# A change to a kernel

A Trainium2 kernel in Tile. Each change is traced through the code before it is run; then its result is given, and at the end why.

## The inputs

The reference program's inputs, by name, type and shape:

~~~text
x: float32 [4096, 512]
adj: int32 [4096, 4096]
L0_gnn_WQ: float32 [512, 512]
L0_gnn_WK: float32 [512, 512]
L0_gnn_WV: float32 [512, 512]
L0_gnn_we: float32 [1, 64]
L0_gnn_be: float32 [1]
L1_gnn_W_self: float32 [512, 512]
L1_gnn_b_self: float32 [512]
L1_gnn_W_nb: float32 [512, 512]
L1_gnn_b_nb: float32 [512]
L1_gnn_W_comb: float32 [1024, 512]
L1_gnn_b_comb: float32 [512]
~~~

## The kernel

This version passes the check below. Parts that the changes do not touch are left out, as marked.

~~~python
from contextlib import ExitStack
import concourse.bass as bass
import concourse.tile as tile
from concourse import mybir
from concourse.bass import ds, ts
from concourse.masks import make_identity
from concourse._compat import with_exitstack
F32 = mybir.dt.float32
BF16 = mybir.dt.bfloat16
I32 = mybir.dt.int32
AF = mybir.ActivationFunctionType
ALU = mybir.AluOpType
AX = mybir.AxisListType
PSUM = bass.MemoryType.PSUM
DRAM = bass.MemoryType.DRAM
P = 128
D = 512
NC = D // P
H = 8
HD = D // H
# ... lines 21 to 25 left out
    st = pool.tile([P, n, 6], F32, tag="ln_st", name="ln_st")
# ... lines 27 to 69 left out
):
    nc = tc.nc
    N = x.shape[0]
    KT = N // P
    TB = 4
# ... lines 75 to 81 left out
    QCH = 1024
    dram = ctx.enter_context(tc.tile_pool(name="dram", bufs=1, space=DRAM))
# ... lines 84 to 94 left out
    with ExitStack() as l0:
# ... lines 96 to 99 left out
        with ExitStack() as pa:
            wp = pa.enter_context(tc.tile_pool(name="w", bufs=1))
            ap = pa.enter_context(tc.tile_pool(name="a", bufs=2))
            pst = pa.enter_context(tc.tile_pool(name="pst", bufs=2, space=PSUM))
            psm = pa.enter_context(tc.tile_pool(name="psm", bufs=4, space=PSUM))
# ... lines 105 to 126 left out
            for b in range(NB):
# ... lines 128 to 140 left out
                for w_s, isq in ((wq_s, True), (wk_s, False)):
                    for e in range(NC):
                        pm = psm.tile([P, TB * P], F32, tag="pm", name="pm")
# ... lines 144 to 166 left out
                for t in range(TB):
                    pm = psm.tile([P, H, HD], F32, tag="pm", name="pv")
# ... lines 169 to 196 left out
        with ExitStack() as pb:
            bp = pb.enter_context(tc.tile_pool(name="b", bufs=2))
            b3 = pb.enter_context(tc.tile_pool(name="b3", bufs=3))
# ... lines 200 to 202 left out
            def load_tile(g, qt):
# ... lines 204 to 208 left out
                for j in range(N // QCH):
                    at = b3.tile([P, QCH], I32, tag="adj", name="adj")
# ... lines 211 to 235 left out
            def scores(u, j):
                g, qt, pr = u["at"]
                for s in range(2):
                    pss = ps_s.tile([P, CH], F32, tag=f"ps{s}", name=f"ps{s}")
                    u["ps"][s] = pss
                    nc.tensor.matmul(
                        pss,
                        u["qT"][s * HD : (s + 1) * HD, pr, :],
                        kT[s * HD : (s + 1) * HD, pr, ts(j, CH)],
                        start=True,
                        stop=True,
                    )
                for s in range(2):
                    h = 4 * g + 2 * pr + s
                    nc.scalar.activation(
                        u["S"][s][:, ts(j, CH)],
                        u["ps"][s],
                        AF.Identity,
                        bias=e_all[:, qt, h : h + 1],
                        scale=HD**-0.5,
                    )
# ... lines 257 to 283 left out
            def values(u, k, hT):
                g, qt, pr = u["at"]
# ... lines 286 to 314 left out
            for ti in range(len(tiles) + 1):
                for pr in range(2):
# ... lines 317 to 347 left out
                    if prev is not None:
                        values(prev, NK - 1, hT)
                        pg, pqt, ppr = prev["at"]
                        if (pg, pqt) == (0, KT - 1):
# ... lines 352 to 354 left out
                    if u is not None:
# ... lines 356 to 358 left out
                        if pr == 0:
                            if g == 0:
                                mask_out(qt, am)
                        if pr == 0 and ti + 1 < len(tiles):
                            loaded = load_tile(*tiles[ti + 1])
                    prev = u
    with ExitStack() as l1:
        rp = l1.enter_context(tc.tile_pool(name="l1res", bufs=1))
        rdeg = rp.tile([P, KT], F32, tag="rdeg", name="rdeg")
        nc.vector.tensor_reduce(rdeg, deg, AX.X, ALU.add)
# ... lines 369 to 372 left out
        with ExitStack() as pf:
            fp = pf.enter_context(tc.tile_pool(name="fold", bufs=1))
            pst = pf.enter_context(tc.tile_pool(name="pst1", bufs=2, space=PSUM))
            psm = pf.enter_context(tc.tile_pool(name="psm1", bufs=4, space=PSUM))
            wS = fp.tile([P, NC, D], F32, tag="wS", name="wS")
            wN = fp.tile([P, NC, D], F32, tag="wN", name="wN")
            bb = fp.tile([P, D], F32, tag="bb", name="bb")
            nc.sync.dma_start(bb, bcomb.rearrange("(o d) -> o d", o=1).to_broadcast([P, D]))
            with tc.tile_pool(name="foldtmp", bufs=1) as ft:
                for k, (wT, bias, dst) in enumerate(((wselfT, bself, wS), (wnbT, bnb, wN))):
                    wt = ft.tile([P, NC, D], F32, tag="wt", name="wt")
                    nc.sync.dma_start(wt, wT.rearrange("(c p) f -> p c f", p=P))
                    wc = ft.tile([P, NC, D], F32, tag="wc", name="wc")
                    nc.sync.dma_start(wc, wcomb[ts(k, D), :].rearrange("(c p) f -> p c f", p=P))
# ... lines 387 to 391 left out
                    for i in range(NC):
                        pm = psm.tile([P, D], F32, tag="pm", name="pmw")
                        for c in range(NC):
                            nc.tensor.matmul(
                                pm, wt[:, c, ts(i, P)], wc[:, c, :],
                                start=(c == 0), stop=(c == NC - 1),
                            )
                        nc.scalar.copy(dst[:, i, :], pm)
                    pm = psm.tile([P, D], F32, tag="pm", name="pmb")
                    for c in range(NC):
                        nc.tensor.matmul(
                            pm, bw[:, c, :], wc[:, c, :], start=(c == 0), stop=(c == NC - 1)
                        )
                    nc.vector.tensor_tensor(bb, pm, bb, ALU.add)
            fq = pf.enter_context(tc.tile_pool(name="f2", bufs=2))
            for qt in range(KT):
# ... lines 408 to 414 left out
                hT = fq.tile([P, NC, P], F32, tag="hT", name="hT1")
                nc.scalar.activation(hT, pt, AF.Relu)
                pg = psm.tile([P, D], F32, tag="pm", name="pg")
                pr_ = psm.tile([P, D], F32, tag="pm", name="pr")
                for dst, w in ((pg, wN), (pr_, wS)):
# ... lines 420 to 423 left out
                split3(nc, fq, pg, Gs[:, qt, 0, :], Gs[:, qt, 1, :], Gs[:, qt, 2, :], [P, D])
                nc.vector.tensor_tensor(R[:, qt, :], pr_, bb, ALU.add)
        with ExitStack() as pc:
            cp = pc.enter_context(tc.tile_pool(name="c", bufs=3))
            psc = pc.enter_context(tc.tile_pool(name="psc", bufs=2, space=PSUM))
            for qt in range(KT):
                mT = cp.tile([P, KT, P], BF16, tag="mT1", name="mT1")
                nc.sync.dma_start(mT, mT_d[qt])
                x1 = cp.tile([P, D], F32, tag="x1", name="x1")
                nc.sync.dma_start(x1, x1_d[ts(qt, P), :])
# ... lines 434 to 440 left out
                y = cp.tile([P, D], F32, tag="y", name="y")
                nc.vector.scalar_tensor_tensor(
                    y, pa_, rdeg[:, qt : qt + 1], R[:, qt, :], ALU.mult, ALU.add
                )
                nc.vector.scalar_tensor_tensor(y, y, 0.0, x1, ALU.max, ALU.add)
                nc.gpsimd.dma_start(out[ts(qt, P), :], y)
SEG = 256
NPL = 4096 // SEG
# ... lines 449 to 456 left out
ROW = D + META
M_X = ROW
ROWX = ROW + D
VKX = D + ROWX
CAPS = (24, 15, 14, 13, 12, 12, 12, 11, 11, 11, 10, 10, 10, 10, 9, 9,
        9, 9, 9, 8, 8, 8, 8, 8, 7, 7, 7, 7, 6, 6, 6, 5)
# ... lines 463 to 469 stand in the diff
def stats_of(nc, pool, x, mv):
    st = pool.tile([P, 6], F32, tag="st_s", name="st_s")
    nc.vector.bn_stats(st, x)
    nc.vector.bn_aggr(mv, st)
def newton(nc, pool, v, r, n, steps):
    c = pool.tile([P, n], F32, tag="nw_c", name="nw_c")
    for _ in range(steps):
        nc.vector.tensor_tensor(c, r, r, ALU.mult)
        nc.vector.tensor_tensor(c, c, v, ALU.mult)
        nc.vector.tensor_scalar(c, c, -0.5, 1.5, ALU.mult, ALU.add)
        nc.vector.tensor_tensor(r, r, c, ALU.mult)
@with_exitstack
def sparse_path(
    ctx, tc, x, adj, wqT, wkT, wvT, we, be, wselfT, bself, wnbT, bnb, wcomb, bcomb, out
):
    nc = tc.nc
    N = x.shape[0]
    KT = N // P
    TB = 2
    NB = KT // TB
    dram = ctx.enter_context(tc.tile_pool(name="sdram", bufs=1, space=DRAM))
    K_d = dram.tile([N + P, VKX], F32, tag="K_d", name="K_d")
    G_d = dram.tile([N + P, D], F32, tag="G_d", name="G_d")
    W_d = dram.tile([N, SEG], F32, tag="W_d", name="W_d")
    X1_d = dram.tile([N, 2, D], F32, tag="X1_d", name="X1_d")
    cp = ctx.enter_context(tc.tile_pool(name="sconst", bufs=1))
    ident = cp.tile([P, P], F32, tag="sid", name="sid")
    make_identity(nc, ident)
    identb = cp.tile([P, P], BF16, tag="sidb", name="sidb")
    beb = cp.tile([P, 1], F32, tag="sbe", name="sbe")
    hio = cp.tile([P, H], F32, tag="hio", name="hio")
    nc.gpsimd.iota(hio, [[1, H]], base=0, channel_multiplier=0, allow_small_or_imprecise_dtypes=True)
    ones = cp.tile([P, P], F32, tag="s1", name="s1")
    nc.vector.memset(ones, 1.0)
    flags = cp.tile([P, KT], F32, tag="flags", name="flags")
    nc.vector.memset(flags, 0.0)
    nfl = [0]
    def flag_col():
        nfl[0] += 1
        return flags[:, nfl[0] - 1 : nfl[0]]
    perm = cp.tile([P, KT], I32, tag="perm", name="perm")
    sidx = cp.tile([P, KT, LIST], I32, tag="sidx", name="sidx")
    smeta = cp.tile([P, KT, 8], F32, tag="smeta", name="smeta")
    cnts = cp.tile([P, KT], F32, tag="cnts", name="cnts")
    bb = cp.tile([P, D], F32, tag="sbb", name="sbb")
    wp = ctx.enter_context(tc.tile_pool(name="sw", bufs=1))
# ... lines 516 to 527 stand in the diff
        nc.sync.dma_start(t, w.rearrange("(c p) f -> p c f", p=P))
        ws[name] = t
    def project(dst, h, w):
        for c in range(NC):
            nc.tensor.matmul(dst, h[:, c, :], w[:, c, :], start=(c == 0), stop=(c == NC - 1))
    with ExitStack() as pa:
        pa.enter_context(tc.manual_schedule())
        lp = pa.enter_context(tc.tile_pool(name="sl", bufs=1))
        li = pa.enter_context(ExitStack())
        ap = li.enter_context(tc.tile_pool(name="sa", bufs=2))
        l3 = pa.enter_context(ExitStack())
        a3 = l3.enter_context(tc.tile_pool(name="sa3", bufs=4))
        pst = pa.enter_context(tc.tile_pool(name="spst", bufs=2, space=PSUM))
        psm = pa.enter_context(tc.tile_pool(name="spsm", bufs=4, space=PSUM))
        psw = pa.enter_context(tc.tile_pool(name="spsw", bufs=2, space=PSUM))
        XB = 4
        st = [dict() for _ in range(KT)]
# ... lines 545 to 547 left out
            st[t]["x"] = xt
        def load_adj(t):
            halves = []
            for j in range(2):
                k = (2 * t + j) % 7
# ... lines 553 to 559 stand in the diff
        def no_self(t):
            j, c = divmod(t * P, N // 2)
            blk = st[t]["adj"][j][:, c : c + P]
            st[t]["own"] = ap.tile([P, P], I32, tag="own", name="own", bufs=3)
            nc.gpsimd.affine_select(
# ... lines 565 to 567 left out
            nc.gpsimd.affine_select(
                out=blk, in_=blk, pattern=[[1, P]], compare_op=ALU.not_equal, fill=0,
# ... lines 570 to 572 left out
        bcs = [cp.tile([P, NC], F32, tag=f"bc{k}", name="bc") for k in range(2)]
# ... lines 574 to 584 left out
        for s in range(NPL):
            nc.vector.tensor_scalar(planes[:, s, :], ident, float(2 ** (s + 8)), None, ALU.mult)
        meta = lp.tile([P, KT, META], F32, tag="meta", name="meta")
        nc.gpsimd.memset(meta, 0.0)
        jrow = lp.tile([P, SEG], BF16, tag="jrow", name="jrow")
        nc.gpsimd.iota(jrow, [[1, SEG]], base=0, channel_multiplier=0, allow_small_or_imprecise_dtypes=True)
# ... lines 591 to 606 left out
        def pads():
            for c in range(0, VKX, D):
                w = min(D, VKX - c)
                nc.gpsimd.dma_start(K_d[N : N + P, c : c + w], zero[:, 0:w])
            nc.gpsimd.dma_start(G_d[N : N + P, :], zero)
        def tables():
            nc.gpsimd.iota(
                slot0, [[P, KT]], base=-N, channel_multiplier=1,
# ... lines 615 to 617 left out
            nc.gpsimd.affine_select(
                out=tri, in_=tri, pattern=[[1, P]], compare_op=ALU.is_gt, fill=0.0,
# ... lines 620 to 632 left out
        def masks(t, j):
            mk = ap.tile([P, N // 2], BF16, tag="mkt", name="mkt", bufs=4)
# ... lines 635 to 638 left out
            st[t].setdefault("mk", []).append(mk)
# ... lines 640 to 645 left out
        def pack(t):
            pw = psw.tile([P, SEG], F32, tag="pw", name="pw")
            nc.tensor.matmul(pw, identb, jrow, start=True, stop=False)
            for s in range(NPL):
                j, i = divmod(s, NPL // 2)
                nc.tensor.matmul(
                    pw, planes[:, s, :], st[t]["mk"][j][:, ts(i, SEG)],
# ... lines 653 to 655 left out
        def stats(t):
# ... lines 657 to 661 left out
        def deviations(t):
# ... lines 663 to 665 left out
            g = ap.tile([P, XB], I32, tag="rs_h", name="rs_h")
            nc.vector.tensor_scalar(g, v.bitcast(I32), 1, None, ALU.logical_shift_right)
            rs = meta[:, t : t + XB, M_LN]
            nc.vector.tensor_scalar(rs.bitcast(I32), g, -1.0, float(MAGIC), ALU.mult, ALU.add)
            newton(nc, ap, v, rs, XB, 3)
            nc.vector.scalar_tensor_tensor(
                meta[:, t : t + XB, M_LN + 1], mv[:, :, 0], -1.0, rs, ALU.mult, ALU.mult
# ... lines 673 to 699 left out
            pv = ps.tile([P, D], F32, tag="pm", name="pv")
# ... lines 701 to 703 left out
            vs = pool.tile([P, D], F32, tag="gs", name="vs")
# ... lines 705 to 722 left out
        def decode(t0, n):
# ... lines 724 to 731 left out
            nc.vector.tensor_scalar(jf, ji, float(1 - 127 * SEG), None, ALU.add)
# ... lines 733 to 736 left out
            pb = lp.tile([P, NBM * LIST], I32, tag="d_pb", name="d_pb")[:, :W]
            yield
            for l in range(LEV):
                nc.vector.tensor_scalar(pb, wf.bitcast(I32), 0x7F800000, None, ALU.bitwise_and)
                nc.vector.scalar_tensor_tensor(
                    cand[:, :, l, :], pb.rearrange("p (t l) -> p t l", l=LIST),
                    float(SEG) / 2**23, jf.rearrange("p (t l) -> p t l", l=LIST),
                    ALU.mult, ALU.add,
# ... lines 745 to 748 left out
            nc.vector.tensor_reduce(f, wf, AX.X, ALU.max)
            nc.vector.tensor_scalar(f, f, 256.0, None, ALU.mult)
# ... lines 751 to 760 left out
            nc.vector.tensor_scalar(cf, cf, 0.0, None, ALU.is_gt)
            mt = meta[:, t0 : t0 + n, :]
            nc.vector.tensor_reduce(
                mt[:, :, M_DEG], cand.rearrange("p t l k -> p t (l k)"), AX.X, ALU.add
# ... lines 765 to 767 left out
            nc.vector.tensor_scalar(z, lf, 0.0, float(N + 1), ALU.is_le, ALU.mult)
# ... lines 769 to 777 left out
            nc.vector.tensor_tensor(mt[:, :, M_RD + 1], rd, sf, ALU.mult)
            yield
            yield
            nc.gpsimd.tensor_tensor(mt[:, :, 0], slot0[:, t0 : t0 + n], sf, ALU.mult)
            nc.gpsimd.tensor_scalar(mt[:, :, 0], mt[:, :, 0], float(N), None, ALU.add)
            pen = mt[:, :, M_PEN : M_PEN + LIST]
            nc.gpsimd.tensor_scalar(pen, mt[:, :, 0:LIST], float(N), NEG, ALU.is_ge, ALU.mult)
            nc.gpsimd.tensor_scalar(pen, pen, beb, None, ALU.add)
            nc.gpsimd.dma_start(
                K_d[ds(t0 * P, n * P), 2 * D : D + ROW].rearrange("(t p) f -> p t f", p=P), mt
            )
        def on(step, t, *args):
            if 0 <= t < KT:
                step(t, *args)
        for t in range(XB):
            stats(t)
# ... lines 794 to 796 left out
        for t in range(XB, 2 * XB - 1):
            stats(t)
        decoding = None
        def decode_some(n):
            for _ in range(n):
                next(decoding, None)
        FROM_X = KT // 2
        for t in range(KT):
            on(load_x, t + 2 * XB)
            on(load_adj, t + 2)
# ... lines 807 to 810 left out
            on(no_self, t + 1)
            on(masks, t, 0)
            on(turned_copy, t)
            on(masks, t, 1)
            on(of_self, t)
            on(norm, t + 1)
            on(keys_out, t - 1)
            if t - 1 in EARLY_V:
                values_out(t - 1, st[t - 1]["pv"], ap, nc.gpsimd)
            on(words_out, t - 2)
            on(pack, t - 1)
            on(keys, t)
            if t in EARLY_V:
                st[t]["pv"] = values(t, psm)
            on(turned, t + 1)
# ... lines 826 to 829 left out
            on(words_top, t - 2)
            on(stats, t + 2 * XB - 1)
            if t % XB == 0 and t + XB < KT:
                deviations(t + XB)
            if t - 1 in BATCHES[1:]:
                if decoding:
                    decode_some(99)
                k = BATCHES.index(t - 1)
                decoding = decode(BATCHES[k - 1], BATCHES[k] - BATCHES[k - 1])
            if decoding:
                decode_some(2 if t < 28 else 4)
        load_w("wq", wqT, "w_a")
        for b in range(4):
            n = (KT - FROM_X) * P // 4
# ... lines 844 to 854 stand in the diff
            for t in late_v[:n]:
                values_out(t, values(t, psm), fo, nc.scalar)
            del late_v[:n]
        rk = pa.enter_context(tc.tile_pool(name="srk", bufs=1))
        one = rk.tile([P, BINS * KT], F32, tag="r_one", name="r_one")
# ... lines 860 to 862 left out
        rank = rk.tile([P, KT], I32, tag="rank", name="rank")
        nc.vector.tensor_scalar(rank, degc, float(BINS - 1), None, ALU.min)
# ... lines 865 to 873 left out
        pts = [psm.tile([P, HF], F32, tag="pm", name="r_pt") for k in range(2)]
        for k in range(2):
            nc.tensor.matmul(pts[k], onesb, ohf[:, ts(k, HF)], start=True, stop=True)
            nc.scalar.copy(tot[:, ts(k, HF)], pts[k])
        pps = [psm.tile([P, HF], F32, tag="pm", name="r_pp") for k in range(2)]
# ... lines 879 to 886 left out
        nc.vector.tensor_tensor_scan(
            acc[:, 1:], one[:, 1:], tot[:, : BINS * KT - 1], 0.0, ALU.mult, ALU.add
# ... lines 889 to 891 left out
        more_values(4)
        nc.vector.tensor_tensor(acc, acc, ohf, ALU.mult)
        nc.vector.tensor_reduce(
            degc, acc.rearrange("p (b t) -> p t b", b=BINS), AX.X, ALU.add
        )
        nc.vector.tensor_copy(rank, degc)
        ri = rk.tile([P, 2, KT], I32, tag="r_i", name="r_i")
# ... lines 899 to 917 left out
        nc.vector.tensor_tensor(
            tk[:, :, 1, :], ohr, pio[:, 0:KT].unsqueeze(2).to_broadcast([P, KT, KT]), ALU.mult
        )
        pp = psm.tile([P, 2, KT], F32, tag="pm", name="r_pm")
        for t in range(KT):
# ... lines 923 to 929 stand in the diff
        decode_some(99)
        p0 = rk.tile([P, KT], F32, tag="r_p0", name="r_p0")
        nc.vector.tensor_copy(p0, pp[:, 0, :])
        nc.vector.scalar_tensor_tensor(perm, pp[:, 1, :], float(P), p0, ALU.mult, ALU.add)
    with ExitStack() as pb:
        gp = pb.enter_context(tc.tile_pool(name="sg", bufs=4))
        bp = pb.enter_context(tc.tile_pool(name="sb", bufs=2))
        xp = pb.enter_context(tc.tile_pool(name="sbx", bufs=8))
        psq = pb.enter_context(tc.tile_pool(name="spsq", bufs=2, space=PSUM))
        pst = pb.enter_context(tc.tile_pool(name="spst2", bufs=2, space=PSUM))
        psm = pb.enter_context(tc.tile_pool(name="spsm2", bufs=3, space=PSUM))
        psk = pb.enter_context(tc.tile_pool(name="spsk", bufs=1, space=PSUM))
        pb.enter_context(tc.manual_schedule())
        def gather(dst, src, idx, at=0):
            last[0] = nc.gpsimd.indirect_dma_start(
                out=dst, out_offset=None, in_=src,
                in_offset=bass.IndirectOffsetOnAxis(ap=idx, axis=0), element_offset=at,
            )
            if at:
                beyond.append(last[0])
# ... lines 950 to 952 left out
        def put_rows(dst, r, src):
            if puts and puts[-1] is last[0]:
                nc.gpsimd.memset(gap, 0.0)
            new = nc.gpsimd.indirect_dma_start(
                out=dst, out_offset=bass.IndirectOffsetOnAxis(ap=perm[:, r : r + 1], axis=0),
                in_=src, in_offset=None,
            )
            for old in puts:
                tc.declare_no_dep(new.ins, old.ins, reason="disjoint rows")
            puts.append(new)
            last[0] = new
        puts, last = [], [None]
        gap = cp.tile([P, 1], F32, tag="gap", name="gap")
        def transposed(src):
            pt = pst.tile([P, NC, P], F32, tag="tr", name="tr")
            for c in range(NC):
                nc.tensor.transpose(pt[:, c, :], src[:, ts(c, P)], ident)
            return pt
# ... lines 971 to 977 stand in the diff
                st[r]["own"] = own
            else:
                km = xp.tile([P, ROWX], F32, tag="km", name="km", bufs=8)
                gather(km, K_d[:, :], perm[:, r : r + 1], D)
            st[r].update(km=km, xg=km[:, M_X:ROWX])
        def lists(r):
            nc.vector.tensor_copy(sidx[:, r, :], st[r]["km"][:, D : D + LIST])
        def query_norm(r):
            s = st[r]
            nc.scalar.copy(smeta[:, r, :], s["km"][:, D + M_DEG : D + M_DEG + 8])
            s["hq"] = bp.tile([P, D], F32, tag="hn", name="hq")
            nc.scalar.activation(
                s["hq"], s["xg"], AF.Relu, bias=smeta[:, r, M_LN + 1 - M_DEG : M_LN + 2 - M_DEG],
                scale=smeta[:, r, M_LN - M_DEG : M_LN + 1 - M_DEG],
# ... lines 992 to 994 left out
        def query_copy(r):
            s = st[r]
            s["hqT"] = bp.tile([P, NC, P], F32, tag="hqT", name="hqT")
            nc.scalar.copy(s["hqT"], s["hqp"])
        def query(r):
            s = st[r]
            s["q"] = psq.tile([P, D], F32, tag="q", name="q")
            project(s["q"], s["hqT"], ws["wq"])
        def key_gathers(r):
            S = CAPS[r]
            tiles = [(st[r]["km"][:, 0:D].unsqueeze(1), 0, 1)]
            todo = []
            for g0 in range(1, S, GRP):
                g = min(GRP, S - g0)
                if r in fused:
                    kv = big[:, ds(others(r) + (g0 - 1) * 2 * D, g * 2 * D)].rearrange(
                        "p (g d) -> p g d", d=2 * D
                    )
                    for i in range(g):
                        todo.append((kv[:, i, :], K_d[:, :], sidx[:, r, g0 + i : g0 + i + 1]))
                    tiles.append((kv[:, :, D:], g0, g))
                    continue
                kg = gp.tile([P, GRP, D], F32, tag="kg", name="kg")
                for i in range(g):
                    todo.append((kg[:, i, :], K_d[:, :], sidx[:, r, g0 + i : g0 + i + 1], D))
                tiles.append((kg[:, :g, :], g0, g))
            st[r]["kg"] = tiles
            return todo
        def value_gathers(r):
            s = st[r]
            s["o"] = xp.tile([P, D], F32, tag="o", name="o", bufs=3)
            return [(s["o"][:, ts(h, HD)], V_h, s["vi"][:, h : h + 1]) for h in range(H)]
        V_h = K_d.rearrange("n (a d) -> (n a) d", d=HD)
        def own_values(r):
            s = st[r]
            s["o"] = xp.tile([P, D], F32, tag="o", name="o", bufs=3)
            if r in wide:
# ... lines 1032 to 1038 stand in the diff
                pr = bp.tile([P, GRP, D], F32, tag="pr", name="pr", bufs=1)
                nc.vector.tensor_tensor(
                    pr[:, :g, :], s["q"].unsqueeze(1).to_broadcast([P, g, D]), kk, ALU.mult
                )
                nc.vector.tensor_reduce(
# ... lines 1044 to 1049 stand in the diff
            S = CAPS[r]
            sc = s["sc"]
            idf = s["km"][:, D : D + LIST]
            pen = s["km"][:, D + M_PEN : D + M_PEN + LIST]
            nc.vector.tensor_tensor(
                sc[:, :S, :], sc[:, :S, :], pen[:, :S].unsqueeze(2).to_broadcast([P, S, H]),
                ALU.add,
            )
            m = bp.tile([P, H], F32, tag="m", name="m")
            nc.vector.tensor_reduce(
                m, sc[:, :S, :].rearrange("p s h -> p h s"), AX.X, ALU.max
            )
            nc.vector.tensor_tensor(
                sc[:, :S, :], sc[:, :S, :], m.unsqueeze(1).to_broadcast([P, S, H]), ALU.subtract
            )
            scf = sc[:, :S, :].rearrange("p s h -> p (s h)")
            if r in fused:
                best = psk.tile([P, LISTV, H], F32, tag="best", name="best")[:, :S, :]
                bf = best.rearrange("p s h -> p (s h)")
                nc.vector.tensor_scalar(bf, scf, TIE, None, ALU.is_ge)
                for k in range(1, S):
                    nc.vector.copy_predicated(
                        s["o"].rearrange("p (h d) -> p h d", h=H),
                        best[:, k, :].bitcast(I32).unsqueeze(2).to_broadcast([P, H, HD]),
                        big[:, ds(others(r) + (k - 1) * 2 * D, D)].rearrange(
                            "p (h d) -> p h d", h=H
                        ),
                    )
                nc.vector.tensor_reduce(cnts[:, r : r + 1], bf, AX.X, ALU.add)
                return
            nc.vector.tensor_scalar(scf, scf, TIE, None, ALU.is_ge)
            nc.vector.tensor_reduce(cnts[:, r : r + 1], scf, AX.X, ALU.add)
            nc.vector.tensor_tensor(
                sc[:, :S, :], sc[:, :S, :], idf[:, :S].unsqueeze(2).to_broadcast([P, S, H]),
                ALU.mult,
            )
            win = bp.tile([P, H], F32, tag="win", name="win")
            nc.vector.tensor_reduce(
                win, sc[:, :S, :].rearrange("p s h -> p h s"), AX.X, ALU.add
            )
            nc.vector.tensor_scalar(win, win, float(N - 1), float(VKX // HD), ALU.min, ALU.mult)
            vi = xp.tile([P, H], I32, tag="vi", name="vi")
            nc.vector.tensor_tensor(vi, win, hio, ALU.add)
            s["vi"] = vi
        def layer1_stats(r):
# ... lines 1095 to 1098 left out
            mv = bp.tile([P, 2], F32, tag="mv1", name="mv1")
            stats_of(nc, bp, xo, mv)
            v = bp.tile([P, 1], F32, tag="v1", name="v1")
            nc.vector.tensor_scalar(v, mv[:, 1:2], EPS, None, ALU.add)
            rs = bp.tile([P, 1], F32, tag="rs1", name="rs1")
            nc.scalar.activation(rs, v, AF.Sqrt)
            s.update(xo=xo, mv=mv, v=v, rs=rs)
        def layer1_norm(r):
# ... lines 1107 to 1109 left out
            newton(nc, bp, v, rs, 1, 1)
            nb = bp.tile([P, 1], F32, tag="nb1", name="nb1")
            nc.vector.scalar_tensor_tensor(nb, mv[:, 0:1], -1.0, rs, ALU.mult, ALU.mult)
            hn = bp.tile([P, D], F32, tag="hn1", name="hn1", bufs=3)
            nc.scalar.activation(hn, xo, AF.Relu, bias=nb, scale=rs)
            s["hn"] = hn
        def layer1_turn(r):
            st[r]["hnp"] = transposed(st[r]["hn"])
        def layer1_copy(r):
            s = st[r]
            s["hT1"] = bp.tile([P, NC, P], F32, tag="hT1", name="hT1")
            nc.scalar.copy(s["hT1"], s["hnp"])
        def layer1(r):
            s = st[r]
            for k, w in (("pg", wN), ("pr", wS)):
                s[k] = psm.tile([P, D], F32, tag="pm", name=k)
                project(s[k], s["hT1"], w)
        def layer1_move(r):
            s = st[r]
            s["gs"] = bp.tile([P, D], F32, tag="gs", name="gs")
            nc.scalar.copy(s["gs"], s["pg"])
        def layer1_out(r):
            s = st[r]
            own = bp.tile([P, D], F32, tag="own", name="own")
            nc.vector.scalar_tensor_tensor(
                own, s["pg"], smeta[:, r, M_RD + 1 - M_DEG : M_RD + 2 - M_DEG], bb,
                ALU.mult, ALU.add,
            )
            nc.vector.tensor_tensor(own, s["pr"], own, ALU.add)
            nc.sync.dma_start(X1_d[ts(r, P), 1, :], own)
# ... lines 1140 to 1154 stand in the diff
                for c in range(NC):
                    nc.vector.tensor_copy(
                        fb[:, ts(c, P)], bcs[k][:, c : c + 1].to_broadcast([P, P])
# ... lines 1158 to 1185 stand in the diff
        def dense_turn(wg):
            wT = wp.tile([P, 2, DENSE, P], I32, tag="w_a", name="wT")
            for a in range(0, DENSE, 2):
                pt = pst.tile([P, NC, P], F32, tag="tr", name="tr")
                for h in range(2):
                    for b in range(2):
                        nc.tensor.transpose(pt[:, 2 * h + b, :], wg[:, a + b, ts(h, P)], ident)
                nc.vector.tensor_copy(
                    wT[:, :, a : a + 2, :], pt.rearrange("p (h b) q -> p h b q", h=2)
                )
            return wT
        fused, apart = list(range(VTILE, KT)), list(range(VTILE))
        turns = apart[:FIRST]
        left, last_tiles, m = apart[FIRST:], fused[-3:], KT - FIRST - 3
        n = m - len(left)
        for k in range(m):
            f = (k + 1) * n // m
            turns.append(fused[f - 1] if f > k * n // m else left.pop(0))
        turns += last_tiles
# ... lines 1205 to 1211 stand in the diff
        ready, tail = [], []
        for r in turns:
            p = pos[r]
            if r in fused:
                ready.append((p + 1, p, r))
            else:
                v = p + 3 if p + 2 > FIRST and turns[p + 2] in apart else p + 2
                plan["value"][r] = v
                ready.append((v + 1, p, r))
        i = 0
        while ready:
            ripe = sorted(e for e in ready if e[0] <= i)
            for e in ripe[: 2 if i >= KT - 4 else 1]:
                ready.remove(e)
# ... lines 1226 to 1232 stand in the diff
                    tail.append(r)
            i += 1
        def on(step, i):
            if 0 <= i < KT:
                return step(turns[i])
            return []
        def late(step, kind, i):
            out_ = []
            for r in turns:
# ... lines 1242 to 1260 stand in the diff
                    for g in q[:n]:
                        gather(*g)
                    del q[:n]
            on(rows, i + 5)
# ... lines 1265 to 1348 stand in the diff
        psd = pd.enter_context(tc.tile_pool(name="spsd", bufs=1, space=PSUM))
        order = pd.enter_context(ExitStack())
        order.enter_context(tc.manual_schedule())
        dacc = [psd.tile([P, D], F32, tag=f"da{r}", name="da") for r in range(DENSE)]
        masks, keys = {}, {}
        def dense_mask(s):
            mk = gp.tile([P, 2, DENSE, P], F32, tag="mk", name="mk")
            nc.vector.tensor_scalar(
                mk.rearrange("p h b q -> p (h b q)").bitcast(I32),
                wT.rearrange("p h b q -> p (h b q)"), 22 - s, 0x40000000,
# ... lines 1359 to 1361 left out
        def dense_keys(s):
            gk = gp.tile([P, 2, D], F32, tag="gk", name="gk")
            nc.scalar.dma_start(
                gk, G_d[ds(s * SEG, SEG), :].rearrange("(h p) f -> p h f", p=P)
            )
            keys[s] = gk
        def dense_sum(s):
            todo = [(h, r) for h in range(2) for r in range(DENSE)]
            if s == NPL - 1:
                todo.sort(key=lambda hr: hr[1])
            for h, r in todo:
                nc.tensor.matmul(
# ... lines 1374 to 1388 stand in the diff
            nc.vector.scalar_tensor_tensor(y, y, 0.0, x1, ALU.max, ALU.add)
            done.append((r, y))
        def put():
            put_rows(out[:, :], *done.pop(0))
        def total(g, n):
            acc = dp.tile([P, D], F32, tag="acc", name="acc", bufs=2)
            nc.vector.tensor_reduce(
                acc, g[:, 0:n, :].rearrange("p n f -> p f n"), AX.X, ALU.add
            )
            return acc
        def halved(g, n):
            while n > 1:
# ... lines 1401 to 1406 left out
        half = cp.tile([P, DENSE], F32, tag="half", name="half")
        nc.vector.tensor_scalar(half, smeta[:, 0:DENSE, M_RD - M_DEG], 0.5, None, ALU.mult)
        done = []
        puts.clear()
# ... lines 1411 to 1416 left out
        s = ahead
        calls = 0
        pace = 11
        x1s = {}
        for r in range(DENSE, KT):
            n = CAPS[r] - 1
# ... lines 1423 to 1429 stand in the diff
                put()
            acc = (total if r < KT - 1 else halved)(gg, n)
            finish(r, acc, smeta[:, r, M_RD - M_DEG : M_RD + 1 - M_DEG], x1s.pop(r))
            calls += n + 1
            while s < NPL and calls >= pace * (s - 2):
                dense_mask(s)
                dense_sum(s)
                s += 1
        while done:
            put()
        for k in range(DENSE):
            finish(k, dacc[k], half[:, k : k + 1], x1s.pop(k))
            put()
        order.close()
    return nc.values_load(fi[0:1, 0:1], min_val=0, max_val=P)
def kernel_body(tc, *args):
    left = sparse_path(tc, *args)
    with tc.If(left > 0):
        general_path(tc, *args)
def program(arrays):
# ... lines 1450 to 1455 left out
    args.append(
# ... lines 1457 to 1478 left out
~~~

## The check

Each version is built for the chip and then run in the instruction-level simulator with its race detector on. The run must end, and the outputs must be finite and agree with the reference within bounds. A version can fail by a data race, a semaphore race, a deadlock, NaN or inf, wrong values, a read of memory that it has not written, or a refusal by the build. The simulator fills memory that was never written with NaN and refuses most reads of bytes that still belong to an earlier tile. Tile gives a tile its slot at its first write; tiles of one tag take their slots in the order in which the code first writes them, while other ready work may be reordered; a deadlock over slots is found when the kernel is built. The race detector takes semaphore waits and drains, with what follows from them, as order. Queue order serves between TensorE's matmuls and transposes, except in the row-tile case below; on another engine it does not order a compute instruction's write after an earlier compute instruction's read, whatever the distance. It also counts as data races, when nothing orders them, two engines on one PSUM bank and 32-partition quadrant, reads included; two matmuls from different row tiles of one tiling mode into one bank and quadrant; and two Pool instructions in which different Q7 cores both read or both write the same 16 partitions, the cores being counted from each operand's start partition. A wait on an engine's compute instruction covers its earlier compute instructions. Most reads of SBUF or PSUM bytes last written under another tensor's name are refused, padding included.

## Change 1, to the kernel above

~~~diff
--- before.py
+++ after.py
@@ -463,7 +463,7 @@
 GRP = 4
 VTILE = 16
 LISTV = CAPS[VTILE]
-FIRST = 7
+FIRST = 4
 GMAX = 10
 DENSE = 8
 MAGIC = 0x5F3759DF
@@ -516,12 +516,33 @@
     EARLY_V = list(range(1, KT - 1, 2))
     late_v = [t for t in range(KT) if t not in EARLY_V]
     RING = 3
-    room = wp.tile([P, KT * D], F32, tag="hT_R", name="hTall")
+    SOON = 5
+    room = wp.tile([P, KT * D], F32, tag="hT_R", name="room")
+    HALF_R = KT * D // 2
     def hT(t):
-        k = RING + late_v0.index(t) if t in late_v0 else EARLY_V.index(t) % RING
-        return room[:, ts(k, D)].rearrange("p (c q) -> p c q", q=P)
+        if t in EARLY_V:
+            at = EARLY_V.index(t) % RING * D
+        else:
+            k = late_v0.index(t)
+            at = (RING + k) * D if k < SOON else HALF_R + (k - SOON) * D
+        return room[:, at : at + D].rearrange("p (c q) -> p c q", q=P)
     late_v0 = list(late_v)
-    spare = room[:, (RING + len(late_v)) * D :]
+    END_R = HALF_R + (len(late_v) - SOON) * D
+    spare = [
+        room[:, at : at + N // 2]
+        for at in (HALF_R - N, HALF_R - N // 2, END_R)
+    ]
+    assert (RING + SOON) * D <= HALF_R - N and END_R + N // 2 <= KT * D
+    F = room[:, 0:HALF_R].rearrange("p (c f) -> p c f", f=D)
+    def load_fold(k):
+        nc.sync.dma_start(
+            F[:, ds(2 * k * NC, NC), :],
+            (wselfT, wnbT)[k].rearrange("(c p) f -> p c f", p=P),
+        )
+        nc.sync.dma_start(
+            F[:, ds((2 * k + 1) * NC, NC), :],
+            wcomb[ts(k, D), :].rearrange("(c p) f -> p c f", p=P),
+        )
     ws = {}
     def load_w(name, w, tag):
         t = wp.tile([P, NC, D], F32, tag=tag, name=name)
@@ -553,7 +574,7 @@
                 if k < 4:
                     at = a3.tile([P, N // 2], I32, tag="adjt", name="adjt")
                 else:
-                    at = spare[:, ts(k - 4, N // 2)].bitcast(I32)
+                    at = spare[k - 4].bitcast(I32)
                 nc.sync.dma_start(at, adj[ts(t, P), ts(j, N // 2)])
                 halves.append(at)
             st[t]["adj"] = halves
@@ -844,11 +865,12 @@
             nc.sync.dma_start(
                 K_d[ds(FROM_X * P + b * n, n), D + M_X : VKX], x[ds(FROM_X * P + b * n, n), :]
             )
-        for t in late_v[6:]:
+        for t in late_v[SOON:]:
             nc.sync.dma_start(K_d[ts(t, P), 0:D], zero)
         nc.sync.dma_start(bb, bcomb.rearrange("(o d) -> o d", o=1).to_broadcast([P, D]))
         for b, bias in zip(bcs, (bself, bnb)):
             nc.sync.dma_start(b, bias.rearrange("(c p) -> p c", p=P))
+        load_fold(1)
         l3.close()
         fo = pa.enter_context(tc.tile_pool(name="sfo", bufs=3))
         def more_values(n):
@@ -923,7 +945,7 @@
             nc.tensor.matmul(
                 pp, ohp[:, t, :], tk[:, t], start=(t == 0), stop=(t == KT - 1)
             )
-        more_values(2)
+        more_values(SOON - 4)
         decode_some(99)
         words_top(KT - 1)
         decoding = decode(BATCHES[-2], KT - BATCHES[-2])
@@ -971,7 +993,7 @@
         st = [dict() for _ in range(KT)]
         def rows(r):
             if r in wide:
-                k = OWNS - 1 - fused.index(r) % OWNS
+                k = wide.index(r) % OWNS
                 own = big[:, OWN0 + k * VKX : OWN0 + (k + 1) * VKX]
                 gather(own, K_d[:, :], perm[:, r : r + 1])
                 km = own[:, D:VKX]
@@ -1032,7 +1054,7 @@
                 nc.scalar.copy(s["o"], s["own"][:, 0:D])
             else:
                 gather(s["o"], K_d[:, :], perm[:, r : r + 1])
-        def scores(r):
+        def scores(r, within):
             s = st[r]
             sc = bp.tile([P, LIST, H], F32, tag="sc", name="sc", bufs=1)
             for kk, g0, g in s["kg"]:
@@ -1044,6 +1066,9 @@
                     sc[:, g0 : g0 + g, :],
                     pr[:, :g, :].rearrange("p g (h d) -> p g h d", h=H), AX.X, ALU.add,
                 )
+                if g0:
+                    within()
+                    within = lambda: None
             s["sc"] = sc
         def winners(r):
             s = st[r]
@@ -1140,15 +1165,6 @@
         def scatter(r):
             put_rows(G_d[:, :], r, st[r]["gs"])
             st[r] = None
-        def load_fold():
-            for k, wT in enumerate((wselfT, wnbT)):
-                nc.sync.dma_start(
-                    F[:, ds(2 * k * NC, NC), :], wT.rearrange("(c p) f -> p c f", p=P)
-                )
-                nc.sync.dma_start(
-                    F[:, ds((2 * k + 1) * NC, NC), :],
-                    wcomb[ts(k, D), :].rearrange("(c p) f -> p c f", p=P),
-                )
         def load_bias():
             for k in range(2):
                 fb = bp.tile([P, D], F32, tag="own", name="fb")
@@ -1158,28 +1174,27 @@
                     )
                 fbs.append(fb)
         fbs = []
-        folded = []
-        def fold(*parts):
-            for k, i, pm in folded:
-                if i < NC:
-                    nc.scalar.copy((wS, wN)[k][:, i, :], pm)
-                else:
-                    nc.vector.tensor_tensor(bb, pm, bb, ALU.add)
-            folded.clear()
-            for k, i in parts:
-                pm = psm.tile([P, D], F32, tag="pm", name="pmw")
-                if i < NC:
-                    left = F[:, ds(2 * k * NC, NC), ts(i, P)]
-                else:
-                    left = fbs[k].rearrange("p (c q) -> p c q", q=P)
-                project(pm, left, F[:, ds((2 * k + 1) * NC, NC), :])
-                folded.append((k, i, pm))
+        biased = []
+        def fold(k, i):
+            pm = psm.tile([P, D], F32, tag="pm", name="pmw")
+            if i < NC:
+                left = F[:, ds(2 * k * NC, NC), ts(i, P)]
+            else:
+                left = fbs[k].rearrange("p (c q) -> p c q", q=P)
+            project(pm, left, F[:, ds((2 * k + 1) * NC, NC), :])
+            if i < NC:
+                nc.scalar.copy((wS, wN)[k][:, i, :], pm)
+            else:
+                biased.append(pm)
+        def fold_bias():
+            for pm in biased:
+                nc.vector.tensor_tensor(bb, pm, bb, ALU.add)
         between = {
-            2: [(0, 0), (0, 1), (0, 2)], 3: [(0, 3), (1, 0), (1, 1)],
-            4: [(1, 2), (1, 3), (0, NC)], 5: [(1, NC)], 6: [],
+            1: [(1, i) for i in range(NC)], 2: [(0, i) for i in range(NC)],
+            3: [(1, NC), (0, NC)],
         }
         def dense_words():
-            wg = bp.tile([P, DENSE, SEG], F32, tag="pr", name="wg", bufs=1)
+            wg = gp.tile([P, DENSE, SEG], F32, tag="kg", name="wg")
             for r in range(DENSE):
                 gather(wg[:, r, :], W_d[:, :], perm[:, r : r + 1])
             return wg
@@ -1205,7 +1220,8 @@
         pos = {r: p for p, r in enumerate(turns)}
         OWN0 = (LISTV - 1) * 2 * D
         OWNS = (KT * D - OWN0) // VKX
-        wide = [r for r in fused if r not in last_tiles]
+        wide = [r for r in fused if r not in last_tiles and pos[r] > 7]
+        big = room
         def others(r):
             return (CAPS[KT - 5] - 1) * 2 * D if r >= KT - 4 and r % 2 == 0 else 0
         plan = {k: {} for k in ("value", "stats", "turn", "layer1", "move")}
@@ -1226,7 +1242,7 @@
                 r = e[2]
                 plan["stats"][r] = i
                 plan["turn"][r] = t = i if i >= KT - 2 else i + 1
-                if t + 1 < KT:
+                if t + 1 < KT - 1:
                     plan["layer1"][r] = t + 1
                     plan["move"][r] = t + 2
                 else:
@@ -1242,19 +1258,29 @@
                 if plan[kind].get(r) == i:
                     out_ += step(r) or []
             return out_
-        big = None
-        for i in range(-5, KT + 1):
+        def tail_turn(r):
+            k = tail.index(r)
+            at = HALF_R + TAIL0 + k * D
+            st[r]["hT1"] = room[:, at : at + D].rearrange("p (c q) -> p c q", q=P)
+            nc.scalar.copy(st[r]["hT1"], st[r]["hnp"])
+        def tail_product(r):
+            s = st[r]
+            s["pg"] = psm.tile([P, D], F32, tag="pm", name="pg")
+            project(s["pg"], s["hT1"], wN)
+        def tail_move(r):
+            s = st[r]
+            s["gs"] = gsl[tail.index(r) // GRP][:, tail.index(r) % GRP]
+            nc.scalar.copy(s["gs"], s["pg"])
+            put_rows(G_d[:, :], r, s["gs"])
+        TAIL0 = KT * D // 2 - len(tail) * D
+        for i in range(-5, KT):
+            if i == -3:
+                load_fold(0)
+            if i == 0:
+                load_bias()
             if i == 1:
-                big = wp.tile([P, KT * D], F32, tag="hT_R", name="big")
-                F = big[:, 0 : 4 * NC * D].rearrange("p (c f) -> p c f", f=D)
-                load_fold()
-                load_bias()
-            if i == 3:
                 wS = wp.tile([P, NC, D], F32, tag="w_b", name="swS")
                 wN = bp.tile([P, NC, D], F32, tag="swN", name="swN", bufs=1)
-            if i == KT:
-                late(layer1_stats, "stats", i)
-                late(layer1_norm, "stats", i)
             a, b = on(key_gathers, i), late(value_gathers, "value", i)
             while a or b:
                 for q, n in ((a, max(1, round(len(a) / max(1, len(b))))), (b, 1)):
@@ -1265,84 +1291,82 @@
             late(layer1_move, "move", i)
             on(query_copy, i + 2)
             late(layer1_copy, "layer1", i)
-            if 0 <= i < KT and turns[i] in fused:
+            early = [r for r in tail if plan["turn"][r] == i - 1]
+            for r in early:
+                tail_turn(r)
+            if i >= 0 and turns[i] in fused:
                 own_values(turns[i])
-            if i == max(between):
-                fold()
-            late(layer1_out, "move", i)
-            if i < KT:
-                late(layer1_stats, "stats", i)
-                if i >= KT - 2:
-                    late(layer1_norm, "stats", i)
+            late(layer1_stats, "stats", i)
+            if i >= KT - 2:
+                late(layer1_norm, "stats", i)
             on(query_norm, i + 4)
             on(query, i + 1)
-            if between.get(i):
-                fold(*between[i])
+            for part in between.get(i, ()):
+                fold(*part)
             late(layer1, "layer1", i)
+            for r in early:
+                tail_product(r)
             if i in (-1, 0):
-                n = 5 if i < 0 else KT
+                n = 6 if i < 0 else KT
                 for t in late_v[:n]:
                     w = values_out(t, values(t, psm), bp, nc.sync)
                     for g in beyond:
                         tc.declare_no_dep(w.ins, g.ins, reason="other columns")
                     written.append(w)
                 del late_v[:n]
-            on(scores, i)
+            if i == max(between) + 1:
+                fold_bias()
+            if i >= 0:
+                scores(turns[i], lambda: late(layer1_out, "move", i))
             late(scatter, "move", i)
+            if i == KT - 2:
+                wg = dense_words()
+                gsl = [gp.tile([P, GRP, D], F32, tag="kg", name="gs") for _ in range(2)]
             on(winners, i)
             if i < KT - 2:
                 late(layer1_norm, "stats", i)
             on(query_turn, i + 3)
-            if i < KT:
-                late(layer1_turn, "turn", i)
+            late(layer1_turn, "turn", i)
+            for r in early:
+                tail_move(r)
             on(lists, i + 4)
-        hTs = gp.tile([P, GRP, NC, P], F32, tag="kg", name="hTs")
-        gss = gp.tile([P, GRP, D], F32, tag="kg", name="gss")
-        for k, r in enumerate(tail):
-            s = st[r]
+        late(layer1_stats, "stats", KT)
+        late(layer1_norm, "stats", KT)
+        for r in tail:
+            if plan["turn"][r] < KT - 1:
+                continue
             if plan["turn"][r] == KT:
                 layer1_turn(r)
-            s["hT1"] = hTs[:, k]
-            nc.scalar.copy(s["hT1"], s["hnp"])
-            s["pg"] = psm.tile([P, D], F32, tag="pm", name="pg")
-            project(s["pg"], s["hT1"], wN)
-            if k == 1:
-                wg = dense_words()
-            s["gs"] = gss[:, k]
-            nc.scalar.copy(s["gs"], s["pg"])
-            put_rows(G_d[:, :], r, s["gs"])
-        for k, r in enumerate(tail):
-            s = st[r]
-            s["pr"] = psm.tile([P, D], F32, tag="pm", name="pr")
-            project(s["pr"], s["hT1"], wS)
-            if k == 0:
-                wT = dense_turn(wg)
-            s["pg"] = s["gs"]
-            layer1_out(r)
-    fl = ExitStack()
-    fp = fl.enter_context(tc.tile_pool(name="sfl", bufs=1))
-    over = fp.tile([P, KT], F32, tag="over", name="over")
-    r = 0
-    while r < KT:
-        e = r
-        while e < KT and CAPS[e] == CAPS[r]:
-            e += 1
-        nc.vector.tensor_scalar(
-            over[:, r:e], smeta[:, r:e, 0], float(CAPS[r] - 1), 256.0, ALU.is_gt, ALU.mult
-        )
-        r = e
-    nc.vector.tensor_scalar(cnts, cnts, float(H), 256.0, ALU.not_equal, ALU.mult)
-    nc.vector.tensor_tensor(over, over, cnts, ALU.max)
-    nc.vector.tensor_tensor(over, over, flags, ALU.max)
-    with tc.tile_pool(name="spsf", bufs=1, space=PSUM) as psf:
-        fm = fp.tile([P, 1], F32, tag="fm", name="fm")
+            tail_turn(r)
+            tail_product(r)
+            tail_move(r)
+        over = bp.tile([P, KT], F32, tag="over", name="over", bufs=1)
+        r = 0
+        while r < KT:
+            e = r
+            while e < KT and CAPS[e] == CAPS[r]:
+                e += 1
+            nc.vector.tensor_scalar(
+                over[:, r:e], smeta[:, r:e, 0], float(CAPS[r] - 1), 256.0, ALU.is_gt, ALU.mult
+            )
+            r = e
+        nc.vector.tensor_scalar(cnts, cnts, float(H), 256.0, ALU.not_equal, ALU.mult)
+        nc.vector.tensor_tensor(over, over, cnts, ALU.max)
+        nc.vector.tensor_tensor(over, over, flags, ALU.max)
+        fm = bp.tile([P, 1], F32, tag="fm", name="fm", bufs=1)
         nc.vector.tensor_reduce(fm, over, AX.X, ALU.max)
         nc.vector.tensor_scalar(fm, fm, 256.0, None, ALU.is_ge)
-        fps = psf.tile([1, 1], F32, tag="fp", name="fp")
+        fps = psk.tile([P, LISTV, H], F32, tag="best", name="fps")[0:1, 0, 0:1]
         nc.tensor.matmul(fps, fm, ones[:, 0:1], start=True, stop=True)
         fi = cp.tile([1, 1], I32, tag="fi", name="fi")
         nc.vector.tensor_copy(fi, fps)
-    fl.close()
+        wT = dense_turn(wg)
+        for r in tail:
+            s = st[r]
+            s["pr"] = psm.tile([P, D], F32, tag="pm", name="pr")
+            project(s["pr"], s["hT1"], wS)
+            s["pg"] = s["gs"]
+            layer1_out(r)
     with ExitStack() as pd:
         dp = pd.enter_context(tc.tile_pool(name="sd", bufs=4))
         gp = pd.enter_context(tc.tile_pool(name="sdg", bufs=3))
@@ -1374,15 +1398,10 @@
                     dacc[r], masks[s][:, h, r, :], keys[s][:, h, :],
                     start=(s == 0 and h == 0), stop=(s == NPL - 1 and h == 1),
                 )
-        x1r = wp.tile([P, KT * D], F32, tag="hT_R", name="x1r")
-        XS = KT // 2
         def load_x1(r):
-            k = x1n[0] % XS
-            x1n[0] += 1
-            x1 = x1r[:, ts(k, 2 * D)].rearrange("p (a f) -> p a f", a=2)
+            x1 = dp.tile([P, 2, D], F32, tag="x1", name="x1", bufs=DENSE + 5)
             nc.sync.dma_start(x1, X1_d[ts(r, P), :, :])
             return x1
-        x1n = [0]
         def finish(r, acc, by, x1):
             x1, y = x1[:, 0, :], x1[:, 1, :]
             nc.vector.scalar_tensor_tensor(y, acc, by, y, ALU.mult, ALU.add)
@@ -1423,7 +1442,7 @@
             for q in [*range(r, min(r + 4, KT)), *(range(DENSE) if r == KT - 1 else ())]:
                 if q not in x1s:
                     x1s[q] = load_x1(q)
-            gg = gp.tile([P, GMAX, D], F32, tag="gg", name="gg", bufs=3)
+            gg = room[:, ds(r % 3 * GMAX * D, GMAX * D)].rearrange("p (n f) -> p n f", f=D)
             for i in range(n):
                 gather(gg[:, i, :], G_d[:, :], sidx[:, r, i + 1 : i + 2])
             if len(done) > 1:
~~~

### Trace

1. Hunks in order.
- FIRST goes 7→4, which changes `turns` and every plan.
- `room` (16384 floats per partition, tag hT_R) gets new offsets for `hT`, `spare`, `F` and `load_fold(k)`.
- `load_adj` uses `spare[k - 4]`.
- `late_v[SOON:]`, `load_fold(1)` and `more_values(SOON - 4)` change counts and timing.
- `rows` indexes slots by `wide.index(r)`. `scores` takes `within`.
- `fold` copies at once and `fold_bias` comes later. `wg` moves to tag kg.
- `wide` is narrowed, `big = room`, and the layer1 bound becomes `t + 1 < KT - 1`.
- The main loop now stops at KT-1. `tail_turn`, `tail_product` and `tail_move` run inside it, and `layer1_out` moves into `scores`.
- `over`, `fm` and `fps` move into the pools of the second phase. `x1` becomes a dp tag, and `gg` a slice of `room`.

2. Room layout. KT = 32, D = 512, N = 4096, HALF_R = 8192. EARLY_V is 1,3,..,29 (15 tiles), so late_v has 17. The ring and SOON part end at (3+5)*512 = 4096, and `HALF_R - N` = 4096. Late tiles 5..16 take 8192..14336, and END_R + 2048 = 16384. Both asserts hold. `load_fold(1)` writes F[8:16], floats 4096..8192, which are spare[0] and spare[1]. It is issued after the loop that uses them, in the same tile, so access tracking orders it.

3. Value counts: 4 + 1 in the first phase, 6 at i = -1, 6 at i = 0, total 17. `load_fold(0)` at i = -3 writes 0..4096, whose late tiles 0..4 were consumed in the first phase. Tiles 5..16 sit above 8192 and are read until i = 0. The first wide row (pos > 7) is written at i = 3. No clash there.

4. `turns` with FIRST = 4: m = 25, n = 13. k = 0 gives f = 0, apart. k = 1 gives 26//25 = 1, fused at pos 5. k = 2 gives 1, apart. k = 3 gives 2, fused at pos 7. The alternation continues: even positions 4..26 are apart, odd positions 5..27 fused. k = 24 gives 13 against 12, so pos 28 is fused, then 29, 30, 31. Fold parts run at i = 1..3, before the first fused key gathers at i = 5 overwrite F.

5. Stats plan. Fused p is ready at p+1. Apart p uses `v = p + 3 if p + 2 > FIRST and turns[p + 2] in apart else p + 2` and is ready at v+1.
- p0..p3 are ready at 3, 4, 5, 6. p5 is ready at 6, p4 and p7 at 8.
- One is taken per i below 28: i=6 p3, i=7 p5, i=8 p4, i=9 p7, and so on to i=26 p22, i=27 p25.
- At i = 28, `ripe[: 2 if i >= KT - 4 else 1]` takes two: p24 (v = 27) and p27.
- At i = 29: p26 (v = 28, since turns[28] is fused) and p28. i = 30: p29. i = 31: p30. i = 32: p31.

6. Turn, layer1 and move. p25 has turn 28, layer1 29, move 30. p24 and p27 have turn 29; 29 + 1 = 30 < 31, so layer1 30 and move 31 for both. p26 and p28 have turn 30, and 31 < 31 fails, so they are tail. p29 has turn 30, p30 turn 31, p31 turn 32. The tail is five tiles: gsl indices 0..4 over two tiles of GRP = 4 fit.

7. Do the PSUM slots of tag pm serve two tiles in one trip? `psm = ... name="spsm2", bufs=3`. At i = 30 `late(layer1, "layer1", i)` allocates p24.pg, p24.pr, p27.pg, p27.pr: four tiles. p25's pair is released by `layer1_out` inside scores at i = 30. What DVE does before that (layer1_stats and norm of p29) needs an ACT Sqrt, and `early` at i = 30 wants a tail member of turn 29, of which there is none. So the first three tiles get slots. p27.pr must then wait for a release among p24.pg, p24.pr and p27.pg. All three are read by `layer1_out`, which reads `s["pg"]` and `s["pr"]`, at move = 31.

8. What stands behind p27.pr on TensorE? Under `manual_schedule` and the in-order matmul stream, the transposes of `late(layer1_turn, "turn", 30)` for p26, p28 and p29 come after it. The Trainium skill's TensorE page says only LDWEIGHTS is pulled ahead and MATMULs keep program order. A transpose is a MATMUL there, so they stay blocked.

9. What must happen before `layer1_out(p24)`? At i = 31 ACT has `layer1_move` for p24 and p27 first; both pg are written, so this passes. Next `early = [r for r in tail if plan["turn"][r] == i - 1]` is p26, p28, p29, and `tail_turn` issues `nc.scalar.copy(st[r]["hT1"], st[r]["hnp"])`. That needs the transposes of step 8, so ACT stops. Only after it on ACT comes `layer1_stats` for p30: `nc.scalar.activation(rs, v, AF.Sqrt)`.

10. DVE at i = 31: `layer1_stats` for p30, then, since i >= KT - 2, `layer1_norm`, whose `newton(nc, bp, v, rs, 1, 1)` reads the Sqrt's `rs`. DVE stops there. `layer1_out(p24)` is issued later, through `within()` in `scores(turns[31], ...)`. ScalarE and VectorE queues are strict FIFO in the Trainium skill's TensorE page, so it cannot pass.

11. The loop closes: TensorE p27.pr waits for DVE `layer1_out(p24)`; that stands behind newton, which waits for ACT Sqrt; that stands behind the tail_turn copy, which waits for TensorE transposes behind p27.pr. Could the old order have been equally bad? It had `late(layer1_out, "move", i)` ahead of `layer1_stats` and no tail copies inside the loop, so DVE reached the release without that Sqrt. The printed hunks remove exactly that placement.

12. Remaining places. `wg` is 8*256 floats, equal to GRP*D, so the kg size is unchanged. `fps` writes the psk slot under its own name before `tensor_copy` reads it. `gg` slices end at 3*10*512 = 15360, below 16384, all in `room`. Tail hT1 sits at 16384 - 5*512 = 13824 upward, over old own slots; same tile, so tracked. META and the left-out lines are not needed for step 11.

13. Weighing: the slot cycle of steps 7 to 11 holds on every schedule, since each queue is in program order, and slot deadlocks are found when the kernel is built. No earlier fault was established. Forecast: the build reports a deadlock around i = 30/31.

Verdict before the run: it deadlocks (chance of passing: 7 in 100).

### Result

The version deadlocked.

~~~text
DeadlockException: Deadlock detected!
Tile pr_7179 (needed by I-7180, InstMatmult from kernel.py::553) is waiting for a slot of tag 'pm' of pool 'spsm2' (bufs=3); all of that tag's slots are held by pg_7164, pg_7174, pr_7169.
If the tiles on a line above must be live at the same time, raise bufs= for their tag or give some of them another tag.
  line 1496, in kernel: r = _run(program(arrays), [arrays], core_ids=[0])
  line 1478, in program: with tile.TileContext(nc) as tc:
~~~

## Trying a fix

Steps 7 to 11 found it: `pr_7179` is p27's `pr`; `pg_7164`, `pr_7169`, `pg_7174` hold `bufs=3`. At `i` = 31 `layer1_out` must precede the Sqrt wait. Separately, `wide.index(28)` = 10 likely gives slot 0 (8192), which tile 28's gathers, 6144 to 11264, overwrite; the old index avoids it.

~~~diff
--- before.py
+++ after.py
@@ -994,5 +994,5 @@
         def rows(r):
             if r in wide:
-                k = wide.index(r) % OWNS
+                k = OWNS - 1 - fused.index(r) % OWNS
                 own = big[:, OWN0 + k * VKX : OWN0 + (k + 1) * VKX]
                 gather(own, K_d[:, :], perm[:, r : r + 1])
@@ -1297,4 +1297,6 @@
             if i >= 0 and turns[i] in fused:
                 own_values(turns[i])
+            if i == KT - 1:
+                late(layer1_out, "move", i)
             late(layer1_stats, "stats", i)
             if i >= KT - 2:
@@ -1318,5 +1320,5 @@
                 fold_bias()
             if i >= 0:
-                scores(turns[i], lambda: late(layer1_out, "move", i))
+                scores(turns[i], lambda: i < KT - 1 and late(layer1_out, "move", i))
             late(scatter, "move", i)
             if i == KT - 2:
~~~

In the last trip VectorE reads p24's pair before anything that needs the Sqrt, so p27's `pr` gets a slot, the transposes run and the tail copies follow. Three tail products then fit three slots. The restored index puts tile 28's row in slot 2, from 8192 + 2 * `VKX`, at least 11264. Slots stay distinct for consecutive wide tiles. The risk is another fault behind the deadlock in the tail or the dense phase, which has not been built before. Chance of passing: 66 in 100.

The patched version passed the check.

The patched version passed; it was not run on a chip. It cures the fault: `layer1_out` frees slots ahead of the `AF.Sqrt` wait. "must precede" is too strong: by the printed order, issuing `layer1_stats` and `layer1_norm` above the `tail_turn` copies would also break the cycle, though that was not run. Trip 31 gives up its deferral of `layer1_out` into `scores`. The slot hunk rests on a guess at left-out `META`, and no run tested it alone, so it is not proven.

## Why change 1 failed

A tile waiting for a slot whose holders are released only behind that wait never gets it. That rule comes from the message and the order comes from the code. Before the change, trips below KT issued `late(layer1_out, "move", i)` ahead of `layer1_stats`, and no trip held a tail copy. Trip KT had the statistics first, with no tail copy ahead of them.

On a chip. The build stops while the instructions are being ordered, so no program exists and nothing reaches a chip.

The trace in hindsight. The forecast was right. Step 7 decided it, by counting four `pm` tiles against three slots, and steps 8 to 11 closed the cycle. Step 3 errs at "The first wide row (pos > 7) is written at i = 3": the first fused position above 7 is 9, and `on(rows, i + 5)` reaches it at i = 4. Its conclusion still stands, since `late_v` is used up at i = 0. Step 11 is too broad about the old order: under `if i == KT:` the old loop issued `layer1_stats` and `layer1_norm` ahead of `layer1_out`, so its claim holds for the trips below KT, trip 31 included. Step 8 takes it that `tc.manual_schedule()` keeps program order, which no printed line defines; the deadlock agrees with it. Step 12 leaves out row 28's own slot: with five slots, which rests on left-out `META`, `wide.index(28) % OWNS` gives slot 0, inside the range that the row's key gathers fill. The failing build stopped before values could show this. The patched version passed with another index, so its run bears out the other offsets of step 12 but not the changed index.

To carry over. When a release such as `layer1_out` is moved later in a hand-ordered loop, count the live tiles of each tag that it frees, in PSUM or SBUF, in the fullest trip, here the one where two tiles share a plan entry. Then follow each engine's order from the waiting tile to the reader that frees a slot, including copies newly placed ahead of it. When a slot index changes, compare each slot's range with the other slices of the same tile.
